# A change to a kernel

A Trainium2 kernel in raw Bass. Each change is traced through the code before it is run; then its result is given, and at the end why.

## The inputs

From the reference program:

~~~python
kernel_name = 'mk_adaln_ffn_d4_seqx_r4_9a1552'
~~~

The reference program's inputs, by name, type and shape:

~~~text
x: float32 [4, 512, 512]
fside_BxSxS_0: float32 [4, 512, 512]
cond_512: float32 [4, 128]
L0_cond_w: float32 [512]
L0_cond_u: float32 [512]
L0_ffn_w_router: float32 [512, 16]
L0_ffn_we1: float32 [16, 512, 256]
L0_ffn_we3: float32 [16, 512, 256]
L0_ffn_we2: float32 [16, 256, 512]
L0_ffn_ws1: float32 [512, 1024]
L0_ffn_ws3: float32 [512, 1024]
L0_ffn_ws2: float32 [1024, 512]
L1_cond_w: float32 [512]
L1_cond_u: float32 [512]
L1_ffn_w_router: float32 [512, 128]
L1_ffn_w_gate: float32 [512, 2048]
L1_ffn_w_up: float32 [512, 2048]
L1_ffn_w_down: float32 [256, 512]
L1_ffn_amplitudes: float32 [128, 8, 2]
L1_ffn_expert_scale: float32 [128]
L1_ffn_shared_w_gate: float32 [512, 512]
L1_ffn_shared_w_up: float32 [512, 512]
L1_ffn_shared_w_down: float32 [512, 512]
L2_cond_w: float32 [512]
L2_cond_u: float32 [512]
L2_ffn_w1: float32 [2048, 512]
L2_ffn_b1: float32 [2048]
L2_ffn_w2: float32 [512, 2048]
L2_ffn_b2: float32 [512]
L3_cond_w: float32 [512]
L3_cond_u: float32 [512]
L3_ffn_w_gate: float32 [2048, 512]
L3_ffn_w_up: float32 [2048, 512]
L3_ffn_w_down: float32 [512, 2048]
~~~

## The kernel

This version passes the check below. Parts that the changes do not touch are left out, as marked.

~~~python
import concourse.bass as bass
from concourse import mybir
F32 = mybir.dt.float32
F32R = mybir.dt.float32r
BF16 = mybir.dt.bfloat16
FP8 = mybir.dt.float8e4
U32 = mybir.dt.uint32
ALU = mybir.AluOpType
ACT = mybir.ActivationFunctionType
AX = mybir.AxisListType
RADD = bass.bass_isa.ReduceOp.add
P = 128
D = 512
C = D // P
NB = 4
S = 512
T = NB * S
Q = S // P
E0, K0 = 16, 4
E1, KB, K1 = 128, 8, 4
HU = 256
F = 2048
SHARED0 = 1024 // HU
SHARED1 = 512 // HU
BLOCK = 32
MAGIC = 12582912.0
# ... lines 27 to 29 left out
def at_least(engine, sem, value):
    if not (isinstance(value, int) and value <= 0):
        engine.wait_ge(sem, value)
def alone(engine, passed):
    engine.nop().then_inc(passed, 1)
def adaln_ffn_kernel(nc, A, out):
# ... lines 36 to 46 left out
    def sem(name):
        return nc.alloc_semaphore(name)
# ... lines 49 to 51 left out
    ratios = dram("ratios", [3, C * NB, P, S], F32)
# ... lines 53 to 59 left out
    XT = sb("XT", [P, C, T], F32)
# ... lines 61 to 68 left out
    wmean = sb("wmean", [P, 2], F32)
    both = place[0]
    Z = [sb("Zh", [P, C, T], F32R), sb("Zl", [P, C, T], F32R)]
# ... lines 72 to 78 left out
    sg = [sb(f"sg{m}", [P, S], F32) for m in range(2)]
# ... lines 80 to 89 left out
    uk = sb("uk", [P, S], F32)
    ek = sb("ek", [P, S], F32)
    ekv = sb("ekv", [P, S], F32)
    euk = sb("euk", [P, S], F32)
    eukv = sb("eukv", [P, S], F32)
    nf = sb("nf", [P, S], F32)
# ... lines 96 to 101 stand in the diff
        n = 4
        for k in shape[1:]:
            n *= k
# ... lines 105 to 123 left out
    mx = ax("mx", [P, Q])
# ... lines 125 to 146 left out
    tq = sb("tq", [P, D], F32)
    qz = sb("qz", [P, D], BF16)
# ... lines 149 to 170 left out
    bank = [nc.alloc_psum_tensor(f"bank{i}", [P, 512], F32) for i in range(8)]
# ... lines 172 to 193 left out
    s_nd = sem("s_nd")
    s_dd = sem("s_dd")
    s_rat = sem("s_rat")
    s_rst = [sem("s_rst0"), sem("s_rst1")]
    s_rld = [sem("s_rld0"), sem("s_rld1")]
# ... lines 199 to 204 stand in the diff
    s_wlo = sem("s_wlo")
    s_h = sem("s_h")
    s_silu = sem("s_silu")
# ... lines 208 to 211 left out
    s_gl = sem("s_gl")
    s_o = sem("s_o")
    s_x = sem("s_x")
# ... lines 215 to 246 left out
    s_t1 = sem("s_t1")
# ... lines 248 to 255 left out
    s_qz = sem("s_qz")
    s_xk = sem("s_xk")
    s_t3 = sem("s_t3")
# ... lines 259 to 289 left out
    s_xc = sem("s_xc")
    N0 = 4 * (SHARED0 + E0)
    U1 = SHARED0 + E0
# ... lines 293 to 298 left out
    def w_parts(pool):
        w1, w3, w2 = pool
        a = w1.rearrange("(c p) h -> p c h", p=P)
        b = w3.rearrange("(c p) h -> p c h", p=P)
        parts = [[(slice(0, HU), a[:, 2 * r:2 * r + 2, :]), (slice(HU, 2 * HU), b[:, 2 * r:2 * r + 2, :])]
                 for r in range(2)]
        if w2 is not None:
            w = w2.rearrange("(m p) d -> p m d", p=P)
            parts.append([(0, w[:, 0:1, :]), (1, w[:, 1:2, :])])
        return parts
    def shared0_pool(u):
        return (A["L0_ffn_ws1"][:, u * HU:(u + 1) * HU], A["L0_ffn_ws3"][:, u * HU:(u + 1) * HU],
                A["L0_ffn_ws2"][u * HU:(u + 1) * HU, :])
    def shared1_pool(u):
        return (A["L1_ffn_shared_w_gate"][:, u * HU:(u + 1) * HU], A["L1_ffn_shared_w_up"][:, u * HU:(u + 1) * HU],
                A["L1_ffn_shared_w_down"][u * HU:(u + 1) * HU, :])
    w_rows = {
        "gate": A["L3_ffn_w_gate"], "up": A["L3_ffn_w_up"],
        "down": A["L3_ffn_w_down"].rearrange("o (q f) -> (o q) f", f=D),
# ... lines 318 to 326 stand in the diff
    LAYS = {0: 0, 1: 1, 2: 2, 4: 3, 5: 4, 6: 5}
    MXD = 10
    ALONG2 = [("w1", s) if s < 4 else ("w2", s - 4) for s in range(8)]
    def loops(engine, n):
        return engine.Fori(0, n)
    bz_t, bx, bh, bg, bu, bo, bq = bank[0], bank[1], bank[2:4], bank[4], bank[5], bank[6], bank[7]
    NT = T // P
# ... lines 334 to 338 left out
    def passes(engine, body):
        def stages(t):
            return "".join(s for s, lag in zip("ABCDE", (-1, 0, 1, 2, 3)) if 0 <= t - lag < NT)
        for t in range(-1, 3):
            body(t, t % 2, stages(t))
        with engine.Fori(0, (NT - 6) // 2) as h:
# ... lines 345 to 355 left out
    def tail_sp(sp):
        sp.wait_ge(s_x, ALLX)
# ... lines 358 to 362 left out
        with nc.allow_non_contiguous_dma("a bias, once"):
            sp.dma_start(b2c[:, :], A["L2_ffn_b2"].rearrange("(c p) -> p c", p=P)).then_inc(s_tb, 16)
        load_ratio(1, r2[0], 0, s_r2[0])
        load_ratio(1, r2[1], 1, s_r2[1])
        sp.dma_start(b1b[:, :], A["L2_ffn_b1"].rearrange("(o f) -> o f", o=1).to_broadcast([P, F])).then_inc(s_tb, 16)
# ... lines 368 to 373 left out
        for t in range(NT + 3):
# ... lines 375 to 380 left out
            if t >= 3:
                e = t - 3
                sp.wait_ge(s_yo, e + 1)
                sp.dma_start(out[e // Q, (e % Q) * P:(e % Q + 1) * P, :].rearrange("p (c k) -> p c k", k=P),
                             XT[:, :, e * P:(e + 1) * P]).then_inc(s_out, 16)
        sp.wait_ge(s_out, 16 * NT)
    def tail_dve(v):
        v.wait_ge(s_x, ALLX)
        v.memset(magic[:, :], MAGIC).then_inc(s_mg, 1)
        def body(t, slot, stages):
            a, i, c, d, e = t + 1, t, t - 1, t - 2, t - 3
            sa, sb2 = stA[1 - slot], stA[slot]
            counts = {}
            def own(name, sem_, per, tile, ins):
                counts[name] = counts.get(name, 0) + 1
                ins.then_inc(sem_, 1)
                v.wait_ge(sem_, per * tile + counts[name])
# ... lines 398 to 412 stand in the diff
            if "B" in stages:
                for k in range(HC):
                    v.wait_ge(s_hp, HC * i + k + 1)
                    hk = hh[:, k * D:(k + 1) * D]
                    v.scalar_tensor_tensor(hk, bh[k % 2][:, :], sb2[:, 4:5], b1b[:, k * D:(k + 1) * D], ALU.mult, ALU.add).then_inc(s_hv, 1)
                    if k:
                        gelu_max(k - 1)
                gelu_max(HC - 1)
                v.wait_ge(s_hm, HC * i + HC)
                own_b(v.tensor_reduce(stB[:, 5:6], stB[:, 8:8 + HC], AX.X, ALU.max))
# ... lines 423 to 428 stand in the diff
                at_least(v, s_mzi, c)
                v.tensor_tensor(z3[:, :], sgk[:, :], bx[:, :], ALU.mult).then_inc(s_z3, 1)
                v.wait_ge(s_z3, c + 1)
                own_c(v.tensor_reduce(bz[0][:, :], blk(z3[:, :]), AX.X, ALU.max, apply_absolute_value=True))
                own_c(v.tensor_scalar(bz[1][:, :].bitcast(U32), bz[0][:, :].bitcast(U32), EXPONENT, None, ALU.bitwise_and))
                at_least(v, s_mz, c)
                own_c(v.tensor_scalar(bz[2][:, :], bz[1][:, :], TINY, 16.0, ALU.max, ALU.mult))
                v.reciprocal(bz[3][:, :], bz[2][:, :]).then_inc(s_bz, 1)
            if "E" in stages:
                v.wait_ge(s_op3, e + 1)
                v.tensor_tensor(tile_x(e), chan(bo), tile_x(e), ALU.add).then_inc(s_yo, 1)
            for k in range(HC):
                if "D" in stages:
                    if k == 0:
                        at_least(v, s_i8, 2 * d)
# ... lines 444 to 450 left out
                if "B" in stages and k < 2:
# ... lines 452 to 454 left out
                    v.tensor_scalar(qh[:, part], hh[:, part], MAGIC, 127.0, ALU.subtract, ALU.min).then_inc(s_qh, 1)
                if "D" in stages and k % 2:
                    part, blocks = slice(k // 2 * HH, (k // 2 + 1) * HH), slice(k // 2 * NI // 2, (k // 2 + 1) * NI // 2)
                    v.wait_ge(s_gv, HC * d + k + 1)
                    v.tensor_reduce(bi[0][:, blocks], blk(it[:, part]), AX.X, ALU.max, apply_absolute_value=True).then_inc(s_m3, 1)
            if "D" in stages:
# ... lines 461 to 466 left out
                v.reciprocal(bi[3][:, :], bi[2][:, :]).then_inc(s_m3, 1)
# ... lines 468 to 482 left out
            if "B" in stages:
                v.wait_ge(s_op2, i + 1)
                v.scalar_tensor_tensor(tile_x(i), chan(bo), stB[:, 7:8], tile_x(i), ALU.mult, ALU.add).then_inc(s_x2, 1)
        passes(v, body)
    def tail_act(act):
        act.wait_ge(s_x, ALLX)
        act.wait_ge(s_mg, 1)
        act.wait_ge(s_tb, 32)
        def begin(n):
            at_least(act, s_t1, n)
            at_least(act, s_t2, n)
            alone(act, s_passed["act"])
            act.activation(z2T[:, :, :], tile_x(n), ACT.Sigmoid).then_inc(s_sg2, 1)
            for c4 in range(C):
                last = act.activation(xcol[:, c4, :], XT[:, c4, bass.ds(n * P, P)], ACT.Identity, bias=b2c[:, c4:c4 + 1])
            last.then_inc(s_xc, 1)
        def body(t, slot, stages):
            a, i, c, d, e = t + 1, t, t - 1, t - 2, t - 3
            if isinstance(t, int) and t == -1:
                begin(0)
            if "C" in stages:
                act.wait_ge(s_x2, c + 1)
                at_least(act, s_z3, c)
# ... lines 506 to 511 stand in the diff
            for k in range(HC):
                if "B" in stages:
                    act.wait_ge(s_hv, HC * i + k + 1)
                    hk = hh[:, k * D:(k + 1) * D]
                    act.activation(hk, hk, ACT.Gelu).then_inc(s_ge, 1)
                if "E" in stages and k in (1, 3):
                    u = k // 2
                    act.wait_ge(s_t8, 2 * e + u + 1)
                    act.activation(ibT[:, u * HT:(u + 1) * HT, :].rearrange("p c t -> p (c t)"), bf(bq), ACT.Copy).then_inc(s_e8, 1)
            for k in range(HC):
                if "D" in stages:
                    act.wait_ge(s_gp, HC * d + k + 1)
                    at_least(act, s_gv, HC * d + k - 1)
                    act.activation(sl[k % 2][:, :], bg[:, :], ACT.Silu).then_inc(s_sl3, 1)
                if "B" in stages and k < 2:
                    part = slice(k * HH, (k + 1) * HH)
# ... lines 528 to 535 stand in the diff
                act.wait_ge(s_t6, c + 1)
                act.activation(mzT[:, :, :].rearrange("p c t -> p (c t)"), bf(bz_t)[:, 0:D], ACT.Copy).then_inc(s_e6, 1)
            if "B" in stages:
                for u in range(2):
                    act.wait_ge(s_t4, 2 * i + u + 1)
                    act.activation(qhT[:, u * HT:(u + 1) * HT, :].rearrange("p c t -> p (c t)"), bf((bq, bz_t)[u]), ACT.Copy).then_inc(s_e4, 1)
        passes(act, body)
    def tail_pool(g):
        g.wait_ge(s_x, ALLX)
        half = slice(NI // 2, NI)
        def ratio_mult(n, slot):
            g.wait_ge(s_sg2, n + 1)
            g.wait_ge(s_r2[slot], 8 * (n - slot) + 16)
            g.tensor_tensor(z2T[:, :, :], z2T[:, :, :], r2[slot][:, :, :], ALU.mult).then_inc(s_z2, 1)
        def body(t, slot, stages):
# ... lines 551 to 556 stand in the diff
                g.tensor_tensor(blk(mzi[:, :]), blk(z3[:, :]), wide_blk(bz[3][:, :], NZ), ALU.mult).then_inc(s_mzi, 1)
                g.wait_ge(s_mz8, c + 1)
# ... lines 559 to 566 stand in the diff
                g.wait_ge(s_i8, 2 * d + 2)
                at_least(g, s_t8, 2 * d)
                alone(g, s_passed["pool"])
                g.tensor_tensor(blk(ib[:, HH:F]), blk(i8[:, HH:F]), wide_blk(bi[2][:, half], NI // 2), ALU.mult).then_inc(s_ibg, 1)
        passes(g, body)
    def tail_pe(pe):
        pe.wait_ge(s_x, ALLX)
# ... lines 574 to 576 left out
            mm.then_inc(done, 1)
        def body(t, slot, stages):
            a, i, c, d, e = t + 1, t, t - 1, t - 2, t - 3
            if "A" in stages:
                pe.wait_ge(s_z2, a + 1)
                turn(lambda k: z2T[:, k, :], C, bz_t, ident, s_t1)
                pe.wait_ge(s_xc, a + 1)
                at_least(pe, s_z3, c)
                turn(lambda k: xcol[:, k, :], C, bx, ident, s_t2)
            for k in range(HC):
                if "B" in stages:
                    if k == 0:
                        pe.wait_ge(s_e3, i + 1)
                        pe.wait_ge(s_wT, 16)
                    at_least(pe, s_hv, HC * i + k - 1)
# ... lines 592 to 601 left out
                if "C" in stages and k == 1:
                    if "A" in stages:
                        pe.wait_ge(s_xk, a + 1)
                    else:
                        pe.wait_ge(s_z3, c)
                    pe.wait_ge(s_r3[1 - slot], 8 * (c - (1 - slot)) + 16)
                    turn(lambda n: r3[1 - slot][:, n, :], C, bx, ident, s_t5)
            if "E" in stages:
                pe.wait_ge(s_wT, 16 * 5)
                pe.wait_ge(s_x2, min(t, NT) if isinstance(t, int) else t)
# ... lines 612 to 628 left out
            if "A" in stages:
                pe.wait_ge(s_qz, a + 1)
# ... lines 631 to 654 left out
    def _(sp):
        vec = lambda name: A[name].rearrange("(c p) -> p c", p=P)
        with nc.allow_non_contiguous_dma("channel tables, once"):
            sp.dma_start(condb[:, :], A["cond_512"].rearrange("(o b) k -> o (b k)", o=1).to_broadcast([P, NB * P])).then_inc(s_small, 16)
# ... lines 659 to 661 left out
        def portion(parts, r, q, slot):
            at_least(sp, s_wlo, q - 1)
            if not isinstance(q, int):
                alone(sp, s_passed["sp"])
            for where, src in parts[r]:
                dst = raw[slot][:, where:where + 1, :] if isinstance(where, int) else raw[slot][:, :, where]
                sp.dma_start(dst, src).then_inc(s_raw[slot], 16)
        def unit(pool, q0, slot0, n=3):
            parts = w_parts(pool)
            for r in range(n):
                portion(parts, r, q0 + r, (slot0 + r) % 2)
# ... lines 673 to 689 left out
        sp.wait_ge(s_rat, NB * C)
        sp.wait_ge(s_z, NB * C)
        sp.wait_ge(s_fst[0], 16 * 8)
        sp.wait_ge(s_fst[1], 16 * 8)
        sp.dma_start(rw_raw[:, :, 0:E0], A["L0_ffn_w_router"].rearrange("(c p) e -> p c e", p=P)).then_inc(s_rwl, 16)
# ... lines 695 to 698 left out
        for b in range(NB):
            sp.wait_ge(s_rev[2], b + 1)
            for q in range(Q):
                sp.dma_start(cw_rows[:, b * S + q * P:b * S + (q + 1) * P], cwT[32 * q:32 * q + E0, 0:P]).then_inc(s_cst, 16)
# ... lines 703 to 705 left out
        def along(j, s8):
            first = sum(len(ALONG[s]) for s in range(s8))
# ... lines 708 to 719 left out
        def cw_load(rows, row, tt, n, slot):
# ... lines 721 to 723 left out
            sp.dma_start(cwb[slot][:, :], src).then_inc(s_cwb[slot], 16)
# ... lines 725 to 730 left out
        def expert_pair(j, last):
            for s8 in range(8):
                if s8 in (0, 4):
                    a = s8 // 4
                    at_least(sp, s_gm, 13 + 6 * j + 3 * a)
                    sp.dma_start(kt[a][:, :], ft[bass.ds(2 * j + a, 1)].rearrange("o p f -> (o p) f")).then_inc(s_kt[a], 16)
                nj, par, tt = j + (s8 + 1) // 8, (s8 + 1) % 8 // 4, (s8 + 1) % 4
                if tt < 3 and not (last and s8 == 7):
                    pool = shared1_pool(0) if last and par == 1 else expert_pool(2 * nj + par + 1)
                    portion(w_parts(pool), tt, 15 + 6 * nj + 3 * par + tt, (15 + 3 * par + tt) % 2)
                ahead_cw(cw_rows, 16, j, s8, last)
                if s8 - 1 in LAYS:
                    k = LAYS[s8 - 1]
                    sp.wait_ge(s_rat, NB * C + 6 * j + k + 1)
                    sp.dma_start(ratios[k % 3, bass.ds(2 * j + k // 3, 1)].rearrange("o p f -> (o p) f"), ro[k % 2][:, :]).then_inc(s_rst[k % 2], 16)
                along(j, s8)
        with loops(sp, E0 // 2 - 1) as j:
            expert_pair(j, False)
# ... lines 749 to 764 stand in the diff
        unit(base_pool(0), PQK, PQK % 2, 2)
        for b in range(NB):
            sp.wait_ge(s_rev[3], b + 1)
            sp.dma_start(ck_rows[:, b * S:(b + 1) * S], ckT[:, :]).then_inc(s_cst, 16)
        sp.wait_ge(s_cst, 16 * (NB * Q + NB))
        portion(w_parts(base_pool(1)), 0, PQK + 2, PQK % 2)
        cw_load(ck_rows, 0, 0, NK, 0)
        def base_pair(j, last):
            for s8 in range(8):
                ahead_cw(ck_rows, NK, j, s8, last)
                nj, npar, ntt = j + (s8 + 1) // 8, (s8 + 1) % 8 // 4, (s8 + 1) % 4
                if ntt < 2 and not (last and s8 in (3, 4, 7)):
                    q = PQK + 4 * nj + 2 * npar + 2 + ntt
                    portion(w_parts(base_pool(2 * nj + npar + 1)), ntt, q, ntt % 2)
                elif last and s8 == 4:
                    sp.wait_ge(s_wlo, PQD - 1)
                    w = A["L1_ffn_w_down"].rearrange("(m p) d -> p m d", p=P)
# ... lines 782 to 795 left out
    def ratio_prep_dve(v, p, buf):
        at_least(v, s_euk, (p if isinstance(p, int) else 0))
        v.tensor_scalar(uk[:, :], buf[:, :], 30.0, None, ALU.min).then_inc(s_kc, 1)
    def lay_dve(v, s, p, l, i, buf):
# ... lines 800 to 802 left out
        v.tensor_scalar(uk[:, :], buf[:, :], one(ub), 30.0, ALU.add, ALU.min).then_inc(s_uk, 1)
# ... lines 804 to 807 left out
        v.tensor_tensor_scan(back[:, S - 1::-1], keep, ekv[:, S - 1::-1], 0.0, ALU.mult, ALU.add).then_inc(s_lay, 1)
        v.wait_ge(s_lay, 4 * s + 1)
        v.scalar_tensor_tensor(nf[:, :], back[:, 1:S + 1], one(dec), nf[:, :], ALU.mult, ALU.add).then_inc(s_lay, 1)
        v.tensor_tensor_scan(df[:, :], keep, ek[:, :], 0.0, ALU.mult, ALU.add)
        v.wait_ge(s_lay, 4 * s + 2)
        v.tensor_tensor_scan(back[:, S - 1::-1], keep, ek[:, S - 1::-1], 0.0, ALU.mult, ALU.add).then_inc(s_lay, 1)
        v.wait_ge(s_lay, 4 * s + 3)
        v.scalar_tensor_tensor(df[:, :], back[:, 1:S + 1], one(dec), df[:, :], ALU.mult, ALU.add).then_inc(s_lay, 1)
    def ratio_dve(v, s, i, dst):
        v.wait_ge(s_nd, 2 * s + 2)
        v.wait_ge(s_euk, s + 1)
        v.tensor_scalar(euk[:, :], euk[:, :], 1e-8, None, ALU.max).then_inc(s_dd, 1)
        v.wait_ge(s_dd, 2 * s + 1)
        v.reciprocal(uk[:, :], euk[:, :]).then_inc(s_dd, 1)
        v.wait_ge(s_dd, 2 * s + 2)
        v.scalar_tensor_tensor(dst, eukv[:, :], ncb[:, bass.ds(i, 1)], uk[:, :], ALU.mult, ALU.mult).then_inc(s_rat, 1)
    @block.vector
    def _(v):
        v.wait_ge(s_small, 16 * 9)
        v.tensor_reduce(tf[:, :], condb[:, :].rearrange("p (b k) -> p b k", k=P), AX.X, ALU.add).then_inc(s_tab, 1)
        v.wait_ge(s_taba, 3)
        v.tensor_scalar(hb_[:, :], tf[:, :], 0.5, 0.5, ALU.mult, ALU.add).then_inc(s_tab, 1)
        v.tensor_scalar(cb4[:, :], tf[:, :], 0.2, 0.8, ALU.mult, ALU.add).then_inc(s_tab, 1)
# ... lines 831 to 838 left out
        def z_mul(zi, par, src):
            v.wait_ge(s_sgm, zi + 1)
            v.tensor_tensor(sg[par][:, :], sg[par][:, :], src, ALU.mult).then_inc(s_zm, 1)
        def setup_batch(b):
            for c in range(C):
# ... lines 844 to 848 left out
                if not (isinstance(i, int) and i == 0):
                    ratio_dve(v, i - 1, i - 1, ro[(c + 1) % 2][:, :])
                    v.wait_ge(s_rat, i)
                    z_mul(i - 1, (c + 1) % 2, ro[(c + 1) % 2][:, :])
                v.tensor_scalar(uk[:, :], kt[c % 2][:, :], 30.0, None, ALU.min).then_inc(s_kc, 1)
# ... lines 854 to 858 left out
        ratio_dve(v, n - 1, n - 1, ro[1][:, :])
        v.wait_ge(s_rat, n)
        z_mul(n - 1, 1, ro[1][:, :])
        def gate(n, m, scale, ready):
            if ready is not None:
                v.wait_ge(s_scw, ready)
                v.tensor_tensor(sg[m][:, :], sg[m][:, :], hbk[m][1][:, :], ALU.mult).then_inc(s_g, 1)
            else:
                v.wait_ge(s_silu, 2 * n + m + 1)
                v.scalar_tensor_tensor(sg[m][:, :], sg[m][:, :], scale, hbk[m][1][:, :], ALU.mult, ALU.mult).then_inc(s_g, 1)
        def add_out(n, tt):
            for d in range(C):
                v.wait_ge(s_o, 4 * n + d + 1)
                xt = XT[:, d, tt * S:(tt + 1) * S]
                v.tensor_tensor(xt, xt, obk[d][:, :], ALU.add).then_inc(s_x, 1)
        def step(n, tt, scale, cnt=None, out=True):
            for m in range(2):
# ... lines 876 to 885 stand in the diff
            ins.then_inc(s_rd, 1)
            v.wait_ge(s_rd, rd[0])
        def router(layer, E):
# ... lines 889 to 898 left out
            v.tensor_tensor(RW[1][:, :, 0:E], rw_raw[:, :, 0:E], RW[0][:, :, 0:E].bitcast(F32), ALU.subtract).then_inc(s_rw, 1)
            if layer:
                v.wait_ge(s_mixa, 1)
                mine(v.tensor_tensor(mix[:, :], amp[:, :, 0], amp[:, :, 1], ALU.add))
# ... lines 903 to 906 left out
            for b in range(NB):
# ... lines 908 to 913 left out
                v.tensor_tensor(pr, lg, wide(mx), ALU.subtract).then_inc(s_lgs, 1)
# ... lines 915 to 967 left out
        def expert_pair(j):
            for s8 in range(8):
# ... lines 970 to 977 left out
                if s8 in (0, 4):
                    a = s8 // 4
                    v.wait_ge(s_kt[a], 16 * (j + 1))
                    v.wait_ge(s_rat, 16 + 6 * j + 3 * a)
                    v.tensor_scalar(uk[:, :], kt[a][:, :], 30.0, None, ALU.min).then_inc(s_kc, 1)
                gate(n, 1, None, 2 * cnt + 2)
                if s8 in LAYS:
                    k = LAYS[s8]
                    if k % 3:
                        v.wait_ge(s_rat, 16 + 6 * j + k)
                    lay_dve(v, 16 + 6 * j + k, 16 + 2 * j + k // 3, 1 + k % 3, 2 * j + k // 3, kt[k // 3])
                add_out(n - 1, (tt - 1) % 4)
                first = sum(len(ALONG[s]) for s in range(s8))
                for k, (kind, _name, _a) in enumerate(ALONG[s8]):
                    if kind == "mx":
                        n_mx = sum(x[0] == "mx" for x in ALONG_FLAT[:first + k])
                        mx_tile(10 * j + first + k, N_MX * j + n_mx)
        with loops(v, E0 // 2) as j:
            expert_pair(j)
        add_out(N0 - 1, 3)
        v.wait_ge(s_ab, 32)
        v.tensor_reduce(absall[:, :], abssum[:, :, :], AX.X, ALU.add).then_inc(s_ws, 1)
        v.wait_ge(s_wsg, 1)
        v.tensor_scalar(wmean[:, :], absall[:, :], 1.0 / (F * D), 1e-5, ALU.mult, ALU.max).then_inc(s_ws, 1)
# ... lines 1002 to 1011 stand in the diff
        v.memset(Ssum[:, :, :], 0.0).then_inc(s_s0, 1)
        v.wait_ge(s_s0, 1)
        def base_pair(j):
            for s8 in range(8):
# ... lines 1016 to 1018 left out
                for m in range(2):
                    gate(n, m, None, 2 * cnt + m + 1)
                    v.wait_ge(s_g, 2 * n + m + 1)
                    st = Ssum[:, m, tt * S:(tt + 1) * S]
                    v.tensor_tensor(st, st, sg[m][:, :], ALU.add).then_inc(s_sadd, 1)
                which = 0 if ALONG2[s8][0] == "w1" else 1
# ... lines 1025 to 1028 left out
                v.tensor_scalar(wt[:, :], wt[:, :], -1.0, MAGIC, ALU.max, ALU.add).then_inc(s_wd, 1)
                v.wait_ge(s_wd, base + 2)
                v.wait_ge(s_wst, 16 * (48 + 8 * j + s8))
                v.tensor_scalar(wo[:, :], wt[:, :], MAGIC, None, ALU.subtract).then_inc(s_wq, 1)
        with loops(v, KB // 2) as j:
            base_pair(j)
        for tt in range(4):
            for d in range(C):
                v.wait_ge(s_o, 4 * (NOUT + tt) + d + 1)
                xt = XT[:, d, tt * S:(tt + 1) * S]
                v.tensor_tensor(xt, xt, obk[d][:, :], ALU.add).then_inc(s_x, 1)
        tail_dve(v)
    @block.scalar
    def _(a):
        a.wait_ge(s_tab, 1)
        a.wait_ge(s_small, 16 * 9)
        a.activation(tf[:, :], tf[:, :], ACT.Sigmoid).then_inc(s_taba, 1)
        a.activation(ew[:, :, :], wv_in[:, :, :], ACT.Exp).then_inc(s_taba, 1)
        a.wait_ge(s_taba, 2)
        a.activation(ew[:, :, :], ew[:, :, :], ACT.Exp, scale=-1.0).then_inc(s_taba, 1)
        a.wait_ge(s_tab, 4 + NB)
        def split_hi(q, half, slot, par, rows, free):
            a.wait_ge(s_raw[slot], 32 * (half + 1))
            for sem_, val in free:
                at_least(a, sem_, val)
            a.activation(W[par][0][:, rows:rows + 2, :], raw[slot][:, :, :], ACT.Copy).then_inc(s_whi, 1)
        def z_hi(zi, par, dst):
            a.wait_ge(s_zm, zi + 1)
            a.activation(dst, sg[par][:, :], ACT.Copy).then_inc(s_zh, 1)
        def zt(t, c, b):
            return t[:, c, bass.ds(b * S, S)]
        def setup_batch(b):
            for c in range(C):
# ... lines 1062 to 1066 left out
                a.activation(kt[c % 2][:, :], hbk[c // 2][c % 2][:, :], ACT.Copy).then_inc(s_fev, 1)
                a.wait_ge(s_kc, i + 1)
                a.activation(ek[:, :], uk[:, :], ACT.Exp).then_inc(s_ek, 1)
                a.wait_ge(s_uk, i + 1)
                a.activation(euk[:, :], uk[:, :], ACT.Exp).then_inc(s_euk, 1)
                a.wait_ge(s_tr, 8 * b + 4 + c + 1)
                a.activation(zt(XT, c, b), obk[c][:, :], ACT.Copy).then_inc(s_xev, 1)
                if not (isinstance(i, int) and i < 2):
                    a.wait_ge(s_z, i - 1)
                a.wait_ge(s_xev, i + 1)
                alone(a, s_passed["act"])
                a.activation(sg[c % 2][:, :], zt(XT, c, b), ACT.Sigmoid).then_inc(s_sgm, 1)
# ... lines 1079 to 1087 left out
        def half(n, m, sg_free, g_par=None):
            a.wait_ge(s_h, 2 * n + m + 1)
            at_least(a, *sg_free)
            a.activation(sg[m][:, :], hbk[m][0][:, :], ACT.Silu).then_inc(s_silu, 1)
            if g_par is not None:
                a.wait_ge(s_g, 2 * n + m + 1)
                at_least(a, s_o, 4 * n - 4)
                a.activation(G[g_par][0][:, m, :], sg[m][:, :], ACT.Copy).then_inc(s_gh, 1)
        def portion(U, par, r, q, half_, free_n=None):
            free = [(s_h, 8 * (U - 1))] if r < 2 else [(s_o, 16 * (U - 1))]
            split_hi(q, half_, (q if isinstance(q, int) else free_n) % 2, par, 2 * r, free)
# ... lines 1099 to 1102 left out
        def router(layer, E):
# ... lines 1104 to 1106 left out
            for b in range(NB):
                r = NB * layer + b
                a.wait_ge(s_rp[0], r + 1)
                a.activation(lgT[:, :], hbk[0][0][:, :], ACT.Copy).then_inc(s_rev[0], 1)
# ... lines 1111 to 1113 left out
                if layer:
                    a.activation(cwT[:, :], hbk[1][0][:, :], ACT.Copy).then_inc(s_rev[2], 1)
                    a.wait_ge(s_rp[3], b + 1)
                    if b:
                        a.wait_ge(s_cst, 16 * (NB * Q + b))
                    a.activation(ckT[:, :], hbk[1][1][0:KB, :], ACT.Copy).then_inc(s_rev[3], 1)
                else:
# ... lines 1121 to 1130 stand in the diff
                            if tt < 2:
                                q = PQK + tt
# ... lines 1133 to 1141 stand in the diff
        def expert_pair(j):
            for s8 in range(8):
                par, tt = s8 // 4, s8 % 4
                n = 16 + 8 * j + s8
                half(n, 0, (s_gl, 2 * n - 1), s8 % 2)
                if s8 in (0, 4):
                    a.wait_ge(s_kc, 16 + 2 * j + s8 // 4 + 1)
                    a.activation(ek[:, :], uk[:, :], ACT.Exp).then_inc(s_ek, 1)
                half(n, 1, (s_gl, 2 * n), s8 % 2)
                if tt < 3:
                    loc = 15 + 3 * par + tt
                    portion(5 + 2 * j + par, (5 + par) % 2, tt, 6 * j + loc, 3 * j + loc // 2, loc)
                if s8 in LAYS:
                    lay_act(16 + 6 * j + LAYS[s8])
                first = sum(len(ALONG[s]) for s in range(s8))
                for k, (kind, name, t) in enumerate(ALONG[s8]):
                    if kind == "abs":
                        a.wait_ge(s_wt, 16 * (10 * j + first + k + 1))
                        col = abssum[:, 0 if name == "w1" else 1, bass.ds(2 * j + t, 1)]
                        alone(a, s_passed["act"])
# ... lines 1162 to 1183 stand in the diff
                n = NK + 8 * j + s8
                for m in range(2):
                    cnt = 2 * (8 * j + s8) + m + 1 - 2
                    free = (s_sadd, cnt) if not (isinstance(cnt, int) and cnt <= 0) else (s_gl, 2 * NOUT)
                    if not isinstance(cnt, int) and s8 == 0:
                        a.wait_ge(s_gl, 2 * NOUT)
                    half(n, m, free)
                if tt < 2 and not (last and par == 1):
                    loc = PQK + 2 * par + 2 + tt
                    portion(UK + 2 * j + par + 1, (UK + par + 1) % 2, tt, 4 * j + loc, 2 * j + loc // 2, loc)
# ... lines 1194 to 1199 left out
        for tt in range(4):
# ... lines 1201 to 1204 left out
            a.activation(W[1][0][:, 2 * (tt % 2):2 * (tt % 2) + 2, :], Ssum[:, :, tt * S:(tt + 1) * S], ACT.Copy).then_inc(s_sh, 1)
        tail_act(a)
    @block.gpsimd
    def _(g):
# ... lines 1209 to 1214 left out
        def ekv_of(p, buf):
            g.wait_ge(s_ek, p + 1)
            g.tensor_tensor(ekv[:, :], ek[:, :], buf[:, :], ALU.mult).then_inc(s_ekv, 1)
        def lay(s, buf):
            g.wait_ge(s_euk, s + 1)
            g.tensor_tensor(eukv[:, :], euk[:, :], buf[:, :], ALU.mult).then_inc(s_gm, 1)
            g.wait_ge(s_lay, 4 * s + 2)
            g.wait_ge(s_gm, s + 1)
            g.tensor_tensor(eukv[:, :], nf[:, :], eukv[:, :], ALU.add).then_inc(s_nd, 1)
            g.wait_ge(s_lay, 4 * s + 4)
            g.tensor_tensor(euk[:, :], df[:, :], euk[:, :], ALU.add).then_inc(s_nd, 1)
        def z_lo(zi, par, dst, hi):
            g.wait_ge(s_zh, zi + 1)
            g.tensor_tensor(dst, sg[par][:, :], hi, ALU.subtract).then_inc(s_z, 1)
        def zt(t, c, b):
            return t[:, c, bass.ds(b * S, S)]
        def setup_batch(b):
            for c in range(C):
# ... lines 1233 to 1235 left out
                if not (isinstance(i, int) and i == 0):
                    cz, bz_ = ((c - 1), b) if c else (C - 1, b - 1)
                    z_lo(i - 1, (c + 1) % 2, zt(Z[1], cz, bz_), zt(Z[0], cz, bz_).bitcast(F32))
# ... lines 1239 to 1241 left out
        z_lo(NB * C - 1, 1, zt(Z[1], C - 1, NB - 1), zt(Z[0], C - 1, NB - 1).bitcast(F32))
        def split_lo(q, slot, par, rows):
            g.wait_ge(s_whi, q + 1)
            g.tensor_tensor(W[par][1][:, rows:rows + 2, :], raw[slot][:, :, :],
                            W[par][0][:, rows:rows + 2, :].bitcast(F32), ALU.subtract).then_inc(s_wlo, 1)
        for r in range(3):
            split_lo(r, r % 2, 0, 2 * r)
        def lo(n, m, par):
            g.wait_ge(s_gh, 2 * n + m + 1)
            g.tensor_tensor(G[par][1][:, m, :], sg[m][:, :], G[par][0][:, m, :].bitcast(F32), ALU.subtract).then_inc(s_gl, 1)
        def weigh(n, m, slot, half_):
# ... lines 1253 to 1263 stand in the diff
        shared_units(0, SHARED0)
        def expert_pair(j):
            for s8 in range(8):
# ... lines 1267 to 1269 left out
                lo(n, 0, s8 % 2)
# ... lines 1271 to 1273 left out
                lo(n, 1, s8 % 2)
# ... lines 1275 to 1277 left out
                if s8 in LAYS:
                    lay(16 + 6 * j + LAYS[s8], kt[LAYS[s8] // 3])
        with loops(g, E0 // 2) as j:
# ... lines 1281 to 1290 stand in the diff
                n = NK + 8 * j + s8
                for m in range(2):
                    weigh(n, m, s8 % 2, 32 + 4 * j + s8 // 2)
# ... lines 1294 to 1301 left out
        for tt in range(4):
            g.wait_ge(s_sh, tt + 1)
            r = 2 * (tt % 2)
            g.tensor_tensor(W[1][1][:, r:r + 2, :], Ssum[:, :, tt * S:(tt + 1) * S],
                            W[1][0][:, r:r + 2, :].bitcast(F32), ALU.subtract).then_inc(s_sl, 1)
# ... lines 1307 to 1309 left out
    def _(pe):
# ... lines 1311 to 1323 left out
        def hidden(n, par, tt, q=None, z=None):
# ... lines 1325 to 1327 left out
            if z is not None:
                pe.wait_ge(s_z, z)
# ... lines 1330 to 1339 left out
        def outputs(o, n, par, g_par, q=None):
            if q is not None:
                pe.wait_ge(s_wlo, q + 3)
            pe.wait_ge(s_gl, 2 * n + 2)
# ... lines 1344 to 1350 left out
        def step(n, par, tt, q_this, q_prev, z=None, out=True):
# ... lines 1352 to 1355 left out
        def shared_units(u0, nu, first, z0):
            for u in range(u0, u0 + nu):
                for tt in range(4):
                    z = z0 + C * (tt + 1) if first and u == u0 else None
                    step(4 * u + tt, u % 2, tt, 3 * u, None, z, out=not (first and u == u0 and tt == 0))
# ... lines 1361 to 1410 left out
        for tt in range(4):
            pe.wait_ge(s_sl, tt + 1)
            o = NOUT + tt
            for d in range(C):
                pe.wait_ge(s_x, 4 * (o - 1) + d + 1)
# ... lines 1416 to 1438 left out
~~~

## The check

Each version is built for the chip and then run in the instruction-level simulator with its race detector on. The run must end, and the outputs must be finite and agree with the reference within bounds. A version can fail by a data race, a semaphore race, a deadlock, NaN or inf, wrong values, a read of memory that it has not written, or a refusal by the build. The simulator fills memory that was never written with NaN and refuses most reads of bytes that still belong to an earlier tile. The race detector takes semaphore waits and drains, with what follows from them, as order. Queue order serves between TensorE's matmuls and transposes, except in the row-tile case below; on another engine it does not order a compute instruction's write after an earlier compute instruction's read, whatever the distance. It also counts as data races, when nothing orders them, two engines on one PSUM bank and 32-partition quadrant, reads included; two matmuls from different row tiles of one tiling mode into one bank and quadrant; and two Pool instructions in which different Q7 cores both read or both write the same 16 partitions, the cores being counted from each operand's start partition. A wait on an engine's compute instruction covers its earlier compute instructions. Most reads of SBUF or PSUM bytes last written under another tensor's name are refused, padding included.

## Change 1, to the kernel above

~~~diff
--- before.py
+++ after.py
@@ -96,6 +96,7 @@
     df = sb("df", [P, S], F32)
     back = sb("back", [P, S + 8], F32)
     ro = [sb(f"ro{u}", [P, S], F32) for u in range(2)]
+    zs = [uk, ek, ekv, euk]
     here = [aux]
     def ax(name, shape, dt=F32):
         t = sb(name, shape, dt, at=here[0])
@@ -199,6 +200,7 @@
     s_sgm = sem("s_sgm")
     s_zm = sem("s_zm")
     s_zh = sem("s_zh")
+    s_zs = sem("s_zs")
     s_z = sem("s_z")
     s_raw = [sem("s_raw0"), sem("s_raw1")]
     s_whi = sem("s_whi")
@@ -318,9 +320,9 @@
         "w1": A["L2_ffn_w1"], "w2": A["L2_ffn_w2"].rearrange("o (q f) -> (o q) f", f=D),
     }
     w_to = {"gate": wq_gate, "up": wq_up, "down": wq_down, "w1": wq1, "w2": wq2}
-    ALONG = {0: [("abs", "w1", 0)], 1: [("mx", "gate", 0)], 2: [("mx", "gate", 1)],
-             3: [("mx", "up", 0), ("abs", "w1", 1)], 4: [("abs", "w2", 0)], 5: [("mx", "up", 1)],
-             6: [("mx", "down", 0)], 7: [("mx", "down", 1), ("abs", "w2", 1)]}
+    ALONG = {0: [("abs", "w1", 0), ("abs", "w1", 1)], 1: [("mx", "gate", 0)], 2: [("mx", "gate", 1)],
+             3: [("mx", "up", 0)], 4: [("abs", "w2", 0), ("abs", "w2", 1)], 5: [("mx", "up", 1)],
+             6: [("mx", "down", 0)], 7: [("mx", "down", 1)]}
     ALONG_FLAT = [x for s in range(8) for x in ALONG[s]]
     N_MX = sum(x[0] == "mx" for x in ALONG_FLAT)
     N_AB = len(ALONG_FLAT) - N_MX
@@ -398,15 +400,6 @@
             own_a = lambda ins: own("a", s_ca, CA, a, ins)
             own_b = lambda ins: own("b", s_cb, CB, i, ins)
             own_c = lambda ins: own("c", s_cc, CC, c, ins)
-            if "A" in stages:
-                v.wait_ge(s_t1, a + 1)
-                own_a(v.tensor_reduce(sa[:, 0:1], bz_t[:, :], AX.X, ALU.max, apply_absolute_value=True))
-                own_a(v.tensor_scalar(sa[:, 1:2], sa[:, 0:1], 1e-5, 1.0 / 127.0, ALU.max, ALU.mult))
-                v.tensor_scalar(sa[:, 4:5], sa[:, 1:2], wmean[:, 0:1], None, ALU.mult)
-                own_a(v.reciprocal(sa[:, 2:3], sa[:, 1:2]))
-                own_a(v.tensor_scalar(tq[:, :], bz_t[:, :], sa[:, 2:3], MAGIC, ALU.mult, ALU.add))
-                at_least(v, s_t3, a)
-                v.tensor_scalar(qz[:, :], tq[:, :], MAGIC, 127.0, ALU.subtract, ALU.min).then_inc(s_qz, 1)
             def gelu_max(k):
                 v.wait_ge(s_ge, HC * i + k + 1)
                 v.tensor_reduce(stB[:, 8 + k:9 + k], hh[:, k * D:(k + 1) * D], AX.X, ALU.max, apply_absolute_value=True).then_inc(s_hm, 1)
@@ -423,6 +416,15 @@
                 own_b(v.tensor_scalar(stB[:, 5:6], stB[:, 5:6], 1e-5, 1.0 / 127.0, ALU.max, ALU.mult))
                 v.reciprocal(stB[:, 12:13], stB[:, 5:6]).then_inc(s_hs, 1)
                 own_b(v.tensor_scalar(stB[:, 7:8], stB[:, 5:6], wmean[:, 1:2], None, ALU.mult))
+            if "A" in stages:
+                v.wait_ge(s_t1, a + 1)
+                own_a(v.tensor_reduce(sa[:, 0:1], bz_t[:, :], AX.X, ALU.max, apply_absolute_value=True))
+                own_a(v.tensor_scalar(sa[:, 1:2], sa[:, 0:1], 1e-5, 1.0 / 127.0, ALU.max, ALU.mult))
+                v.tensor_scalar(sa[:, 4:5], sa[:, 1:2], wmean[:, 0:1], None, ALU.mult)
+                own_a(v.reciprocal(sa[:, 2:3], sa[:, 1:2]))
+                own_a(v.tensor_scalar(tq[:, :], bz_t[:, :], sa[:, 2:3], MAGIC, ALU.mult, ALU.add))
+                at_least(v, s_t3, a)
+                v.tensor_scalar(qz[:, :], tq[:, :], MAGIC, 127.0, ALU.subtract, ALU.min).then_inc(s_qz, 1)
             if "C" in stages:
                 v.wait_ge(s_sg3, c + 1)
                 v.wait_ge(s_t5, c + 1)
@@ -506,6 +508,8 @@
                 alone(act, s_passed["act"])
                 act.activation(chan(sgk), tile_x(c), ACT.Sigmoid).then_inc(s_sg3, 1)
             if "A" in stages:
+                if not (isinstance(a, int) and a == NT - 1):
+                    begin(a + 1)
                 act.wait_ge(s_t2, a + 1)
                 alone(act, s_passed["act"])
                 act.activation(tile_x(a), chan(bx), ACT.Copy).then_inc(s_xk, 1)
@@ -528,8 +532,6 @@
                     act.wait_ge(s_hs, i + 1)
                     act.activation(hh[:, part], hh[:, part], ACT.Identity, bias=magic[:, 0:1], scale=stB[:, 12:13]).then_inc(s_ht, 1)
             if "A" in stages:
-                if not (isinstance(a, int) and a == NT - 1):
-                    begin(a + 1)
                 act.wait_ge(s_t3, a + 1)
                 act.activation(qzT[:, :, :].rearrange("p c t -> p (c t)"), bf(bq)[:, 0:D], ACT.Copy).then_inc(s_e3, 1)
             if "C" in stages:
@@ -551,6 +553,8 @@
             a, c, d = t + 1, t - 1, t - 2
             if isinstance(t, int) and t == -1:
                 ratio_mult(0, 0)
+            if "A" in stages and not (isinstance(a, int) and a == NT - 1):
+                ratio_mult(a + 1, slot)
             if "C" in stages:
                 g.wait_ge(s_bz, c + 1)
                 at_least(g, s_mz8, c)
@@ -559,8 +563,6 @@
                 at_least(g, s_t6, c)
                 alone(g, s_passed["pool"])
                 g.tensor_tensor(blk(mzb[:, :]), blk(mz8[:, :]), wide_blk(bz[2][:, :], NZ), ALU.mult).then_inc(s_mz, 1)
-            if "A" in stages and not (isinstance(a, int) and a == NT - 1):
-                ratio_mult(a + 1, slot)
             if "D" in stages:
                 g.wait_ge(s_m3, 5 * d + 5)
                 g.tensor_tensor(blk(it[:, HH:F]), blk(it[:, HH:F]), wide_blk(bi[3][:, half], NI // 2), ALU.mult).then_inc(s_iug, 1)
@@ -749,16 +751,24 @@
         expert_pair(E0 // 2 - 1, True)
         sp.wait_ge(s_rst[0], 16 * 24)
         sp.wait_ge(s_rst[1], 16 * 24)
-        for i in range(NB * C):
-            if i >= 2:
-                sp.wait_ge(s_zm, NB * C + i - 1)
-            sp.dma_start(ro[i % 2][:, :], ratios[0, i]).then_inc(s_rld[i % 2], 16)
-        sp.wait_ge(s_zm, 2 * NB * C)
+        def load_ratios1(lo, hi):
+            for i in range(lo, hi):
+                if i >= 2:
+                    sp.wait_ge(s_zm, NB * C + i - 1)
+                sp.dma_start(ro[i % 2][:, :], ratios[0, i]).then_inc(s_rld[i % 2], 16)
+        second = w_parts(shared1_pool(1))
+        q0 = 3 * (U1 + 1)
+        load_ratios1(0, 2 * C + 2)
+        portion(second, 0, q0, q0 % 2)
+        load_ratios1(2 * C + 2, 3 * C + 2)
+        portion(second, 1, q0 + 1, (q0 + 1) % 2)
+        load_ratios1(3 * C + 2, NB * C)
+        portion(second, 2, q0 + 2, q0 % 2)
+        sp.wait_ge(s_z, 2 * NB * C)
         sp.wait_ge(s_kt[0], 16 * 8)
         sp.dma_start(rw_raw[:, :, :], A["L1_ffn_w_router"].rearrange("(c p) e -> p c e", p=P)).then_inc(s_rwl, 16)
         sp.dma_start(es[:, :], A["L1_ffn_expert_scale"].rearrange("(o e) -> o e", o=1).to_broadcast([P, E1])).then_inc(s_rwl, 16)
         sp.dma_start(amp[:, :, :], A["L1_ffn_amplitudes"]).then_inc(s_rwl, 16)
-        unit(shared1_pool(1), 3 * U1 + 3, (3 * U1 + 3) % 2)
         def base_pool(k):
             cols = lambda w: w.rearrange("d (k h) -> k d h", h=HU)[bass.ds(k, 1)].rearrange("o d h -> (o d) h")
             return (cols(A["L1_ffn_w_gate"]), cols(A["L1_ffn_w_up"]), None)
@@ -876,10 +886,12 @@
                 gate(n, m, scale, None if cnt is None else 2 * cnt + m + 1)
             if out:
                 add_out(n - 1, (tt - 1) % 4)
-        def shared_units(u0, nu, scale, first):
+        def shared_units(u0, nu, scale, first, z_more=None):
             for u in range(nu):
                 for tt in range(4):
                     step(4 * (u0 + u) + tt, tt, scale, out=not (first and u == 0 and tt == 0))
+                    if z_more is not None and tt < 2:
+                        z_more(tt + 2)
         rd = [0]
         def mine(ins):
             rd[0] += 1
@@ -1002,10 +1014,15 @@
         v.wait_ge(s_ws, 2)
         v.reciprocal(wscale[:, :], wmean[:, :]).then_inc(s_ws, 1)
         v.wait_ge(s_ws, 3)
-        for i in range(NB * C):
-            v.wait_ge(s_rld[i % 2], 16 * (i // 2 + 1))
-            z_mul(NB * C + i, i % 2, ro[i % 2][:, :])
-        shared_units(U1, 1, 1.0, True)
+        def z_batch(b):
+            for i in range(b * C, (b + 1) * C):
+                v.wait_ge(s_rld[i % 2], 16 * (i // 2 + 1))
+                v.wait_ge(s_zs, i + 1)
+                z = zs[i % C][:, :]
+                v.tensor_tensor(z, z, ro[i % 2][:, :], ALU.mult).then_inc(s_zm, 1)
+        z_batch(0)
+        z_batch(1)
+        shared_units(U1, 1, 1.0, True, z_batch)
         router(1, E1)
         shared_units(U1 + 1, 1, 1.0, False)
         add_out(NOUT - 1, 3)
@@ -1121,10 +1138,12 @@
                     if b:
                         a.wait_ge(s_cst, 16 * Q * b)
                     a.activation(cwT[:, 0:P], hbk[1][0][:, 0:P], ACT.Copy).then_inc(s_rev[2], 1)
-        def shared_units(u0, nu, total):
+        def shared_units(u0, nu, z_more=None):
             for u in range(u0, u0 + nu):
                 for tt in range(4):
                     out_step(4 * u + tt, tt % 2)
+                    if z_more is not None and tt < 2:
+                        z_more(tt + 2)
                     if tt < 3:
                         q = 3 * (u + 1) + tt
                         if u + 1 >= UK:
@@ -1133,9 +1152,9 @@
                                 portion(u + 1, (u + 1) % 2, tt, q, q // 2)
                         else:
                             portion(u + 1, (u + 1) % 2, tt, q, q // 2)
-        shared_units(0, 2, None)
+        shared_units(0, 2)
         router(0, E0)
-        shared_units(2, 2, None)
+        shared_units(2, 2)
         def lay_act(s):
             a.wait_ge(s_uk, s + 1)
             a.activation(euk[:, :], uk[:, :], ACT.Exp).then_inc(s_euk, 1)
@@ -1162,22 +1181,23 @@
                         a.activation(wt[:, :], wt[:, :], ACT.Abs, accum_out=col).then_inc(s_ab, 1)
         with loops(a, E0 // 2) as j:
             expert_pair(j)
-        for i in range(NB * C):
-            b, c = i // C, i % C
-            zi = NB * C + i
-            if c == 0:
-                a.wait_ge(s_x, 4 * (N0 - NB + b + 1))
-            a.wait_ge(s_z, zi - 1)
-            if i == 0:
-                a.wait_ge(s_gl, 2 * N0)
-            a.activation(sg[i % 2][:, :], zt(XT, c, b), ACT.Sigmoid).then_inc(s_sgm, 1)
-            if i:
-                z_hi(zi - 1, (i - 1) % 2, zt(Z[0], (i - 1) % C, (i - 1) // C))
-        z_hi(2 * NB * C - 1, 1, zt(Z[0], C - 1, NB - 1))
-        a.wait_ge(s_z, 2 * NB * C)
-        shared_units(U1, 1, None)
+        def z_batch(b):
+            a.wait_ge(s_x, 4 * (N0 - NB + b + 1))
+            for c in range(C):
+                i = b * C + c
+                if b == 0:
+                    a.wait_ge(s_rat, NB * C + 6 * E0 // 2)
+                    a.wait_ge(s_nd, 2 * (NB * C + 6 * E0 // 2))
+                at_least(a, s_z, NB * C + i - 3 if b else 0)
+                a.activation(zs[c][:, :], zt(XT, c, b), ACT.Sigmoid).then_inc(s_zs, 1)
+            for c in range(C):
+                a.wait_ge(s_zm, NB * C + b * C + c + 1)
+                a.activation(zt(Z[0], c, b), zs[c][:, :], ACT.Copy).then_inc(s_zh, 1)
+        z_batch(0)
+        z_batch(1)
+        shared_units(U1, 1, z_batch)
         router(1, E1)
-        shared_units(U1 + 1, 1, None)
+        shared_units(U1 + 1, 1)
         def base_pair(j, last):
             for s8 in range(8):
                 par, tt = s8 // 4, s8 % 4
@@ -1253,11 +1273,13 @@
             g.wait_ge(s_silu, 2 * n + m + 1)
             g.wait_ge(s_cwb[slot], 16 * (half_ + 1))
             g.tensor_tensor(sg[m][:, :], sg[m][:, :], cwb[slot][:, :], ALU.mult).then_inc(s_scw, 1)
-        def shared_units(u0, nu):
+        def shared_units(u0, nu, z_more=None):
             for u in range(u0, u0 + nu):
                 for tt in range(4):
                     for m in range(2):
                         lo(4 * u + tt, m, tt % 2)
+                    if z_more is not None and u == u0 and tt < 2:
+                        z_more(tt + 2)
                     q = 3 * (u + 1) + tt
                     if tt < (3 if u + 1 < UK else 2):
                         split_lo(q, q % 2, (u + 1) % 2, 2 * tt)
@@ -1281,10 +1303,13 @@
             expert_pair(j)
         g.wait_ge(s_ws, 1)
         g.partition_all_reduce(absall[:, :], absall[:, :], P, RADD).then_inc(s_wsg, 1)
-        for i in range(NB * C):
-            z = (i % C, i // C)
-            z_lo(NB * C + i, i % 2, zt(Z[1], *z), zt(Z[0], *z).bitcast(F32))
-        shared_units(U1, SHARED1)
+        def z_batch(b):
+            for c in range(C):
+                g.wait_ge(s_zh, NB * C + b * C + c + 1)
+                g.tensor_tensor(zt(Z[1], c, b), zs[c][:, :], zt(Z[0], c, b).bitcast(F32), ALU.subtract).then_inc(s_z, 1)
+        z_batch(0)
+        z_batch(1)
+        shared_units(U1, SHARED1, z_batch)
         def base_pair(j, last):
             for s8 in range(8):
                 par, tt = s8 // 4, s8 % 4
~~~

### Trace

1. Hunks in order.
 - `zs = [uk, ek, ekv, euk]`: a new list over four existing [P, S] tiles. `s_zs`: a new semaphore.
 - `ALONG`: both w1 abs tiles in step 0, both w2 abs tiles in step 4. Touches `wt`, `s_wt`, `s_ab`, `abssum`.
 - Tail DVE: stage A moves after stage B (`bz_t`, `stA`, `tq`, `qz`, `s_qz`).
 - Tail ACT: `begin(a + 1)` moves before `s_xk`. Tail Pool: `ratio_mult` moves before stage C.
 - SP: ratio reloads into `ro` are interleaved with portions 63..65, and the wait is now `s_z` 32.
 - DVE, ACT and Pool: the layer-1 z work becomes `z_batch` on `zs`, with batches 2 and 3 inside shared unit U1.

2. Constants: SHARED0 = 4, SHARED1 = 2, N0 = 80, U1 = 20, NB*C = 16. Pool skips the layer-1 `s_z` waits only for batch 0. `ALONG_FLAT` keeps 10 entries, 6 mx and 4 abs.

3. Are the `zs` tiles free at batch 0? ACT waits `s_rat` >= 64 and `s_nd` >= 128. There are 16 + 6*8 = 64 lays, and SP's last wait on it in `expert_pair` is 16 + 42 + 5 + 1 = 64, so 64 is reached inside the expert pairs. `s_rat` 64 follows the last `reciprocal(uk, euk)` and every scan that reads `ek` or `ekv`. `s_nd` 128 follows Pool's last write of `euk`; its earlier reads of `ek` are covered too. All four tiles are free, and each is written whole before it is read.

4. Reuse of `zs[c]`: for i = 4, ACT waits `s_z` >= 16+4-3 = 17, Pool's subtract for i = 0. For i = 15 the wait is 28, which is i = 11. Pool's subtract waits `s_zh`, ACT's Copy waits `s_zm`, and DVE's multiply waits `s_zs`. So the `s_z` wait covers every reader. For b = 0 the wait is 0, and step 3 covers it.

5. `ro`: load i waits `s_zm` >= 16+i-1, the multiply of i-2. i = 2 gives 17 and i = 15 gives 30. On `s_rld[i % 2]` the value 16*(i//2+1) can only be met by its own load, since load i+2 is issued after multiply i. Loads 0 and 1 follow the `s_rst` waits for the stores out of `ro`. No data or semaphore race there.

6. Can SP's new order hang? Loads 0..9: load 9 needs multiply 7, in batch 1. Portion 63 needs `s_wlo` 62. The expert loop's last pair splits 60, 61 and 62, giving 63, so it passes. Loads 10..13 need multiplies 8..11, batch 2, whose loads 8 and 9 are out and 10 and 11 follow at once. Portion 64 needs 63, already met. Loads 14 and 15 need multiplies 12 and 13 of batch 3, whose loads 12 and 13 are issued. Portion 65 needs `s_wlo` 64, Pool's split of 63 in step n = 80. That needs ACT's split of 63 after its batch 2, and none of this needs portion 65. No cycle.

7. Portion counts: q = 63 takes slot 1 and half 31, so `s_raw[1]` >= 1024. Slots `q0 % 2`, `(q0+1) % 2`, `q0 % 2` are the parities of 63, 64 and 65. W[1] is freed by `s_h` >= 8*20 = 160 and `s_o` >= 320, both from n <= 79. These hold.

8. Engines in unit U1. PE hidden(80) waits `s_z` 20 and hidden(81) waits 24, both met by batches 0 and 1. Gate(80) then ACT, DVE and Pool batch 2, after Pool's lo(80). DVE step 81 runs `add_out(80, 0)`, needing outputs(80), which needs `s_gl` 162, incremented before Pool's batch 2. Hidden(82) wants 28, batch 2. Hidden(83) wants 32, batch 3, placed after step 81 on all three engines. No engine waits on a batch placed behind its own blocked instruction.

9. `XT` and `Z` hazards. Does `add_out` overwrite a tile before its sigmoid reads it? Batch 2 reads tile 2, while `add_out(80)` and `add_out(81)` write tiles 0 and 1. Tile 2 is written by add_out(82) at step 83, after DVE waited `s_zs` 12. Tile 3 comes later still. `Z` writes follow `s_zm`, issued after DVE's `add_out(N0 - 1, 3)`, so all layer-0 hidden reads are done. PE reads an earlier tile while tile 2 or tile 3 is written, with no overlap.

10. `sg`: the removed `s_gl` 2*N0 wait protected sigmoids into `sg`, which no longer exist. The next `sg` writer is `half(80, ...)` with its own `at_least(a, *sg_free)`. The argument given by `out_step` is left out. However, DVE waits `s_x` through outputs(79), and PE outputs(79) waited `s_gl` 160; hidden(80) waits `s_z` 20, which follows that DVE work. So `s_h` for n = 80 already implies `s_gl` 160.

11. The router load now waits `s_z` 32, later than `s_zm` 32. Should `rw_raw` share bytes with `zs`, Pool's reads are over. DVE's router comes after gate(83), which hidden(83) with `s_z` 32 precedes.

12. `ALONG`: ACT waits `s_wt` at 16*(10j+first+k+1), with `first` rederived, so the first pair gives 16 and 32. The second load must wait for the first Abs. SP's guard in `along` is left out. Adjacent abs entries occurred before (the step 3 to step 4 pair), and two entries in one step as well. The new adjacency is mx at the wrap followed by abs; the guard for it is not printed. ACT's first Abs needs nothing that SP issues after its second load: portion tt = 0 was issued one step earlier and `kt` precedes `along`. `abssum` columns 2j+t stay distinct.

13. Tail ACT: `begin(a + 1)` waits `s_t1` and `s_t2` >= a+1, so PE has read `z2T` and `xcol`. At t = -1, `begin(0)` then `begin(1)` waits both at 1; PE gets there through `s_z2` 1 from Pool's `ratio_mult(0, 0)` and `s_xc` 1. The later copy into `tile_x(a)` touches tile a, while begin reads tile a+1. PE's wait on `s_xk` is only delayed.

14. Does earlier begin let PE overwrite `bz_t` early in the next body? PE's `turn` for t+1 sits behind PE's wait `s_qz` for a, so DVE's A reads are covered. ACT's e4 read of `bz_t` feeds `qhT`; PE's wait before using it lies in left-out lines, but DVE's `s_op2` wait shows those matmuls are in the same body. The e6 read precedes e4 on ACT, so an e4 wait covers it.

15. Tail DVE: stage B reads `stA[slot]`, A writes `stA[1 - slot]`, with no clash. `sa[:, 4:5]` was last read in the previous body by the instruction with `s_hv`, followed there by `s_ge` waits. `tq`: its old read carries `s_qz`, and `s_t1` a+1 follows PE's wait on it. Stage B needs `s_hp` and `s_ge`, neither fed by `s_qz` of this body. Stage C stays behind A, so transposes fed by it still follow the `bz_t` reads.

16. Tail Pool: `ratio_mult(t+2, t%2)`: at t = -1, n = 1, slot 1, `s_r2[1]` >= 16. It needs ACT's begin, which needs `s_x2` c+1 from DVE's previous body and PE's first turns. PE's turns need `s_z3` c, also of the previous body. None needs Pool's stage C of this body, so no cycle.

17. Forecast: no printed line gives a fault. The riskiest new access is the sigmoid into `zs[c]`, closed by the `s_rat` 64 and `s_nd` 128 waits and then by `s_z` NB*C+i-3. What remains is the unseen guard in `along` at the wrap. A pass is expected.

Verdict before the run: it passes the check (chance of passing: 82 in 100).

### Result

The version failed with a data race.

~~~text
PsumBankConflict: PSUM bank conflict (core 0): PE WRITE(bank1) and the earlier Activation READ(bank1) both use PSUM bank 1, partitions 0-31, and nothing orders them: the earlier instruction is Activation instruction #770 and engine PE is only synchronized with Activation instructions through #769.
Prior Instruction I-5975 : ACT Activation out=[dt.float32@XT_49_set:[[8192, 128], [2048, 4], [1, 128]]] in=[dt.float32@bank1_set:[[512, 128], [1, 512]], 0, 1, 0] func=ActivationFunctionType.Copy  update:S[s_xk]++1
Current Instruction I-11134 :  PE Matmult wait:S[s_xc]>=2 out=[dt.float32@bank1_set:[[512, 128], [1, 128]]] in=[dt.float32@ident_50_set:[[128, 128], [1, 128]], dt.float32@xcol_167_set:[[512, 128], [1, 128]]] start_tensor_calc=True stop_tensor_calc=True is_transpose=True tile_size=(128, 128) tile_position=(0, 0) 
~~~

## Trying a fix

PE's transpose of `xcol` into `bx` (bank 1), waiting `s_xc` >= 2, is unordered after ACT's Copy out of `bx` that increments `s_xk`. PE knows ACT through #769; that Copy is #770. `s_xc` 2 means a = 1, body t = 0. Formerly `begin(1)` followed the Copy of tile 0, so `s_xc` 2 covered it; moving `begin(a + 1)` above the Copy set the fault off. `at_least(pe, s_z3, c)` is no wait with c = -1, and c = 0 leaves body 1 equally open. From t = 2, PE's own `s_xk` wait in the previous body's C stage covers it. PE must wait for `s_xk` >= a before this transpose; that keeps the early `begin`. The other printed `bx` transpose already waits for `s_xk` or `s_z3`.

~~~diff
--- before.py
+++ after.py
@@ -584,4 +584,5 @@
                 turn(lambda k: z2T[:, k, :], C, bz_t, ident, s_t1)
                 pe.wait_ge(s_xc, a + 1)
+                at_least(pe, s_xk, a)
                 at_least(pe, s_z3, c)
                 turn(lambda k: xcol[:, k, :], C, bx, ident, s_t2)
~~~

For a = 1 and a = 2 the new wait orders the transpose after the Copy of tile a - 1; for a = 0 it vanishes. That Copy stands in ACT's previous body and needs only `s_t2` >= a, from PE's previous body, so no cycle arises. The remaining risk is a second ordering in left-out tail lines that the late `begin` or the early stage A supplied; bank 0 and `bq` look covered by `s_qz` and the evacuation waits. Chance of passing: 83 in 100.

The patched version passed the check.

The run confirms that the added wait cures the fault; the patched version was not run on a chip. "c = 0 leaves body 1 equally open" is false: `s_qz` 2 already orders tile 1's Copy there, through DVE's `s_ge` waits. So the wait is redundant after body 0, and one at t = 0 would do. "needs only `s_t2` >= a" omits ACT's earlier queue waits, such as `begin`'s `s_t1`. No valid overlap is lost.

## Why change 1 failed

The deciding rule is the check's: a wait on an engine's compute instruction covers its earlier compute instructions, never its later ones. Program order on ACT, Copy first and `begin` second, was the protection before the change. The Trainium skill's page "PSUM — Partial Sum Buffer" agrees that TensorE and ScalarE on one bank and quadrant must be ordered. On a chip an overlap raises `PSUM_COLLISION` and can spoil the data copied into `XT`.

The trace in hindsight. Step 13 went wrong: "PE's wait on `s_xk` is only delayed." It checked `z2T`, `xcol` and the `XT` tiles but never asked who protects `bx` from PE's next turn. The only printed PE wait on `s_xk` in the failing version is under `if "C" in stages and k == 1`, and stage C first appears at t = 1. Writing out the bodies t = -1 and t = 0 would have shown no printed PE wait before that write that reaches the copy. Step 14 put the right question, but only for `bz_t`.

Later bodies are covered by printed waits. At t = 0, `s_qz` 2 now follows DVE's `s_ge` waits, and those gelus follow the copy on ACT. From t = 1, PE waits `s_xk` itself.

Step 2 is also false: it is ACT that has no `s_z` wait in batch 0. Pool raises `s_z` and waits `s_zh`. Step 10 names the wrong semaphore: in `add_out` DVE waits `s_o`, which PE's outputs raise, and it raises `s_x` itself. Its conclusion does not depend on that name. Step 17 names the guard in `along` as what remains, but the run failed on the ordering that step 13 missed.

To carry over. When an increment is moved ahead of another instruction on its engine, list each wait on that semaphore, and each wait reached from it through another engine, and ask which skipped instruction it used to cover. Replay the pipeline's first bodies, where waits belonging to later stages are absent.
